# A change to a kernel

A Trainium2 kernel in raw Bass. Each change is traced through the code before it is run; then its result is given, and at the end why.

## The inputs

From the reference program:

~~~python
kernel_name = 'mk_xattn_ffn_d2_seqx_r4_84fd2f'
~~~

The reference program's inputs, by name, type and shape:

~~~text
x: float32 [8, 256, 256]
ctx_1024: float32 [8, 256, 256]
L0_xattn_ifgate_w: float32 [16, 768]
L0_xattn_ifgate_b: float32 [16]
L0_xattn_outnorm_w: float32 [256]
L0_ffn_w1: float32 [1024, 256]
L0_ffn_b1: float32 [1024]
L0_ffn_w2: float32 [256, 1024]
L0_ffn_b2: float32 [256]
L1_ffn_Wg: float32 [256, 8]
L1_ffn_bg: float32 [8]
L1_ffn_W1: float32 [8, 256, 1024]
L1_ffn_b1: float32 [8, 1024]
L1_ffn_W2: float32 [8, 1024, 256]
L1_ffn_b2: float32 [8, 256]
~~~

## The kernel

This version passes the check below. Parts that the changes do not touch are left out, as marked.

~~~python
import math
import numpy as np
import concourse.bass as bass
from concourse import mybir
from contextlib import ExitStack
F32, BF16, I32 = mybir.dt.float32, mybir.dt.bfloat16, mybir.dt.int32
ALU = mybir.AluOpType
ACT = mybir.ActivationFunctionType
AX = mybir.AxisListType
P = 128
B, S, D = 8, 256, 256
T = B * S
NT = T // P
TB = S // P
NC = D // P
NH, DH = 8, 32
NBH = B * NH
VH = DH + 1
VA = NH * VH
F0 = 1024
# ... lines 21 to 27 stand in the diff
LOG_FORGET = float(np.log(np.float32(1.0 - 1e-7)))
MAGIC = 1.5 * 2.0 ** 23
CAP = 15.0
LOWEST = -3.0e38
GT = 512
NG = T // GT
SW = S + P
HG = 4
VG = HG * VH
SPLIT_PIECES = 4
# ... lines 38 to 44 stand in the diff
    def __call__(self, ins):
        self.n += 1
        ins.then_inc(self.sem, 1)
        self.eng.wait_ge(self.sem, self.base + self.n)
    def enter(self):
        self.entry = self.base + self.n
    def loop(self, it, steps):
        self.base, self.n = self.entry + it * steps, 0
    def passed(self, steps):
        assert self.n == steps, (self.n, steps)
    def leave(self, its, steps):
        self.base, self.n = self.entry + its * steps, 0
class Space:
    def __init__(self, *pools):
        self.pools = [[p, 0, p.shape[1]] for p in pools]
    def cut(self, *shape, dt=F32, pool=None):
        n = int(np.prod(shape[1:]))
        words = (n + 1) // 2 if dt == BF16 else n
        for k, entry in enumerate(self.pools):
            view, at, size = entry
            if at + words <= size and pool in (None, k):
                entry[1] += words
                v = view[0:shape[0], at:at + words]
                break
        else:
            raise AssertionError(("no room", shape, [(a, s) for _, a, s in self.pools]))
        if dt != F32:
            v = v.bitcast(dt)
        if len(shape) > 2:
            names = "abcd"[:len(shape) - 1]
            v = v.rearrange(f"p ({' '.join(names)}) -> p {' '.join(names)}",
                            **{names[k]: shape[k + 1] for k in range(len(names) - 1)})
        return v
def row(view, i):
    v = view[:, bass.ds(i, 1)]
    if len(v.shape) == 3:
        return v.rearrange("p a n -> p (a n)")
    return v.rearrange("p a m n -> p (a m) n") if len(v.shape) == 4 else v
def tile_of(view, i):
    return view[:, i] if isinstance(i, int) else row(view, i)
def col_of(mv, i):
    return tile_of(mv, i)[:, 0:1]
def cell(v, i):
    return v[:, i:i + 1] if isinstance(i, int) else v[:, bass.ds(i, 1)]
def flat(v):
    return v.rearrange("p a n -> p (a n)") if len(v.shape) == 3 else v.rearrange("p a b n -> p (a b n)")
def wide(v, n):
    return v.unsqueeze(len(v.shape)).broadcast_to([*v.shape, n])
def program(nc, A, out):
    cx = ExitStack()
    with cx:
        def sb(name, shape, dt=F32):
            return cx.enter_context(nc.sbuf_tensor(name, shape, dt))
        x_all = sb("x_all", [P, NT, D])
        vaug_t = sb("vaug", [P, NT * VA])
# ... lines 100 to 106 stand in the diff
        identb = sb("identb", [P, P], BF16)
        ones_f = sb("ones_f", [P, P])
        stats = sb("stats", [P, NT, 6])
        mv = sb("mv", [P, NT, 2])
        veps = sb("veps", [P, NT])
        rstd = sb("rstd", [P, NT])
        rr = sb("rr", [P, NT])
        mhalf = sb("mhalf", [P, NT * NH])
        vaug = vaug_t[:, :].rearrange("p (k n) -> p k n", k=NT)
        w2v = w2pair[:, :].rearrange("p (a e n) -> p a e n", a=2, e=E)
        w2hi, w2lo = w2v[:, 0], w2v[:, 1]
        scratch = w2pair[:, :].bitcast(F32)
        region, aux, vaug_flat = region_t[:, :], aux_t[:, :], vaug_t[:, :]
        row_buf = nc.dram_tensor("row_buf", [NBLK * BLK, 2 * D], BF16, kind="Internal").ap()
        y_buf = nc.dram_tensor("y_buf", [NBLK * BLK, D], F32, kind="Internal").ap()
        w_in = cx.enter_context(nc.semaphore("w_in"))
        w_split = cx.enter_context(nc.semaphore("w_split"))
        w_chain = cx.enter_context(nc.semaphore("w_chain"))
        zero_in = cx.enter_context(nc.semaphore("zero_in"))
        passed_gate = cx.enter_context(nc.semaphore("passed_gate"))
        def gate(pool):
            pool.sem_inc(passed_gate, 1)
        def layer_stats(dve, chain, var_ready):
            for i in range(NT):
# ... lines 131 to 135 left out
            dve.tensor_scalar(veps[:, :], mv[:, :, 1], LN_EPS, None, ALU.add).then_inc(var_ready, 1)
        def split_piece(pool, n, k, hi, lo):
# ... lines 138 to 140 left out
            w = slice(k * NC * FE // SPLIT_PIECES, (k + 1) * NC * FE // SPLIT_PIECES)
            pool.tensor_copy(hi[:, w], wstage[:, w]).then_inc(w_chain, 1)
            pool.wait_ge(w_chain, n * SPLIT_PIECES + k + 1)
            last = pool.tensor_tensor(lo[:, w], wstage[:, w], hi[:, w], ALU.subtract)
            if k == SPLIT_PIECES - 1:
                last.then_inc(w_split, 1)
        def load_w(sp, n):
            if not isinstance(n, int) or n:
                sp.wait_ge(w_split, n)
            sp.dma_start(wstage[:, :], A["wall"][bass.ds(n, 1)].rearrange("a p n -> p (a n)")).then_inc(w_in, 16)
        space = Space(scratch, aux)
# ... lines 152 to 165 left out
        with ExitStack() as c:
            sem = lambda n: c.enter_context(nc.semaphore("g_" + n))
            x_in = [sem(f"x_in{q}") for q in range(NQT)]
# ... lines 169 to 171 left out
            zb_ready, xn_ready, tp_ready, qt_ready, pre_ready = sem("zb_ready"), sem("xn_ready"), sem("tp_ready"), sem("qt_ready"), sem("pre_ready")
# ... lines 173 to 175 left out
            tpp = c.enter_context(nc.psum_tensor("tpp", [P, 2, NC, QT * P], F32))
            gp = c.enter_context(nc.psum_tensor("gp", [P, 512], F32))
            selp = c.enter_context(nc.psum_tensor("selp", [P, 2, 2, S], F32))
            tabp = c.enter_context(nc.psum_tensor("tabp", [P, 512], F32))
# ... lines 180 to 190 left out
            h = slice(0, NBH)
            with nc.Block() as block:
                @block.sync
                def _(sp):
                    xv = A["x"].rearrange("(k p) d -> p k d", p=P)
                    for q in range(NQT):
                        sp.dma_start(x_all[:, QT * q:QT * q + QT, :], xv[:, QT * q:QT * q + QT, :]).then_inc(x_in[q], 16)
                    for k in range(NT):
                        sp.dma_start(vaug[:, k, :].rearrange("p (h c) -> p h c", h=NH)[:, :, 0:DH],
                                     A["ctx"][k * P:(k + 1) * P, :].rearrange("p (h c) -> p h c", h=NH)).then_inc(ctx_in, 16)
                    load_w(sp, 0)
                    sp.wait_ge(const_ready, 1)
                    nz = NBLK * BT // NZ
                    assert nz * NZ == NBLK * BT
                    for z in range(NZ):
                        sp.dma_start(row_buf[z * nz * P:(z + 1) * nz * P, :].rearrange("(k p) n -> p k n", p=P),
                                     zeros.bitcast(BF16).unsqueeze(1).broadcast_to([P, nz, 2 * D])).then_inc(zero_in, 16)
                    sp.wait_ge(ctx_in, 16 * NT)
                @block.gpsimd
                def _(pool):
                    chain = Chain(pool, chp)
                    def root(q):
                        n = slice(QT * q, QT * q + QT)
# ... lines 214 to 221 left out
                    pool.tensor_copy(identb[:, :], ident[:, :]).then_inc(made, 1)
# ... lines 223 to 241 left out
                    pool.tensor_copy(heads, pick.unsqueeze(2).broadcast_to([P, NH, P]))
# ... lines 243 to 251 left out
                    chain(pool.tensor_tensor(br[h], bb[h], bparts[h, 0], ALU.subtract))
                    chain(pool.tensor_copy(bparts[h, 1], br[h]))
                    pool.tensor_tensor(bparts[h, 2], br[h], bparts[h, 1], ALU.subtract).then_inc(bp_ready, 1)
                @block.tensor
                def _(pe):
                    pe.wait_ge(made, 1)
                    pe.wait_ge(zb_ready, 1)
                    def window(cc, b):
                        return Z[:, cc, 56 - NH * b:56 - NH * b + P]
                    for half in range(2):
                        pe.wait_ge(kt_in[half], 16)
                        for b in range(4 * half, 4 * half + 4):
                            for cc in range(NC):
                                pe.matmul(gp[:, 0:S], window(NC + cc, b), kT[:, cc, b * S:(b + 1) * S], start=(b == 0 and cc == 0), stop=False)
                    def gates(q):
                        pe.wait_ge(qt_ready, q + 1)
                        for b in range(2 * q, 2 * q + 2):
                            for cc in range(NC):
                                last = pe.matmul(gp[:, 0:S], window(cc, b), qT[:, cc, b * S:(b + 1) * S], start=False,
                                                 stop=(b == B - 1 and cc == NC - 1))
                        return last
                    for q in range(NQT):
# ... lines 274 to 276 left out
                        for cc in range(NC):
                            for t in range(QT):
                                last = pe.transpose(tpp[:, q % 2, cc, t * P:(t + 1) * P], xn[:, q % 2, t, cc * P:(cc + 1) * P], ident[:, :])
                        last.then_inc(tp_ready, 1)
# ... lines 281 to 299 left out
                def _(dve):
# ... lines 301 to 303 left out
                    for gate_, at in ((0, 56), (1, 120)):
                        n = slice(gate_ * NH, gate_ * NH + NH)
                        dve.tensor_copy(Z[:, 0:NC, at:at + NH], wif[:, 0:NC, n])
                        dve.tensor_tensor(Z[:, NC:2 * NC, at:at + NH], wif[:, NC:2 * NC, n], wif[:, 2 * NC:3 * NC, n], ALU.add)
                    dve.tensor_scalar(ifb, ifb, 1.0 / CAP, None, ALU.mult)
                    dve.tensor_scalar(gain, gain, 1.0, None, ALU.add).then_inc(zb_ready, 1)
                    def normalize(q):
                        dve.wait_ge(rstd_ready, q + 1)
                        if q >= 2:
                            dve.wait_ge(tp_ready, q - 1)
                        for t in range(QT):
                            i = QT * q + t
                            last = dve.tensor_scalar(xn[:, q % 2, t, :], x_all[:, i, :], mv[:, i, 0:1], rstd[:, i:i + 1],
                                                     ALU.subtract, ALU.mult)
                        last.then_inc(xn_ready, 1)
                    for q in range(NQT):
                        dve.wait_ge(x_in[q], 16)
# ... lines 321 to 326 left out
                        n = slice(QT * q, QT * q + QT)
                        dve.tensor_scalar(veps[:, n], mv[:, n, 1], LN_EPS, None, ALU.add).then_inc(var_ready, 1)
# ... lines 329 to 334 left out
                    dve.scalar_tensor_tensor(bb[h], th[h], CAP, L[h], ALU.mult, ALU.add).then_inc(b_ready, 1)
# ... lines 336 to 338 left out
                    dve.tensor_tensor(mr[h], L[h], M[h], ALU.subtract).then_inc(m_ready, 1)
# ... lines 340 to 343 left out
                    dve.tensor_tensor(mparts[h, 2], nM[h], mparts[h, 1], ALU.subtract).then_inc(mp_ready, 1)
# ... lines 345 to 351 left out
                def _(act):
                    chain = Chain(act, cha)
                    act.dma_start(wif, A["ifwT"].rearrange("(c p) n -> p c n", p=P)).then_inc(small_in, 16)
                    act.dma_start(ifb, A["ifb"]).then_inc(small_in, 16)
                    act.dma_start(gain, A["outnorm"].partition_broadcast(P)).then_inc(small_in, 16)
# ... lines 357 to 360 left out
                    for q in range(NQT):
                        n = slice(q * QT * P, (q + 1) * QT * P)
                        act.wait_ge(tp_ready, q + 1)
                        act.activation(qT[:, 0, n], tpp[:, q % 2, 0, :], ACT.Copy)
                        act.activation(qT[:, 1, n], tpp[:, q % 2, 1, :], ACT.Copy).then_inc(qt_ready, 1)
# ... lines 366 to 369 left out
                    act.activation(soft[h], ex[h], ACT.Ln, bias=1.0).then_inc(lg_ready, 1)
# ... lines 371 to 375 left out
                    act.activation(tab[h, S + P:2 * S], M[h, P:S], ACT.Exp, bias=M[h, P - 1:P], scale=-1.0).then_inc(tab_ready, 1)
                    act.wait_ge(selm_ready, 1)
                    chain(act.activation(PM, selp[:, 0, :, :], ACT.Copy))
        with ExitStack() as c:
            sem = lambda n: c.enter_context(nc.semaphore("m_" + n))
# ... lines 381 to 399 left out
            NU = 4
            UN = B * NU
            BANK = (1, 0, 1, 1)
            with nc.Block() as block:
# ... lines 404 to 408 left out
                def _(pe):
# ... lines 410 to 424 left out
                    def decay(n):
                        b, i, g = n // NU, n % NU // 2, n % 2
                        at, rows, hb = BANK[n % NU], slice(32 * (b % 4), 32 * (b % 4) + 32), b // 4
# ... lines 428 to 472 left out
                def _(act):
# ... lines 474 to 483 left out
                    for n in range(UN):
# ... lines 485 to 487 left out
                        act.activation(flat(ew[:, n % 2]), argp[:, BANK[n % NU], :], ACT.Exp).then_inc(exp_done, 1)
# ... lines 489 to 494 left out
                def _(pool):
# ... lines 496 to 502 left out
                    def residual(b):
# ... lines 504 to 506 left out
                        pool.tensor_tensor(xs, xs, yb[:, b % 2], ALU.add).then_inc(y_used, 1)
# ... lines 508 to 524 left out
                def _(dve):
                    chain = Chain(dve, ch)
                    def diagonal(b):
# ... lines 528 to 530 left out
                        dve.tensor_tensor(sbd[:, b % 2], argp[:, 0, 0:NC * VG].rearrange("p (g n) -> p g n", g=NC),
                                          flat(blk).unsqueeze(1).broadcast_to([P, NC, VG]), ALU.mult).then_inc(st_read, 1)
# ... lines 533 to 542 left out
                    def joined(b):
                        dve.wait_ge(pv_done, NU * b + 4)
                        dve.wait_ge(o_read, b + 1)
                        dve.tensor_tensor(pva[:, b % 2, 1, :], pvp[:, 1, 0:VA], ofar, ALU.add).then_inc(pv1_read, 1)
# ... lines 547 to 556 left out
                    def normed(b):
# ... lines 558 to 561 left out
                        dve.tensor_scalar(rs, ms, 1.0 / DH, 1e-6, ALU.mult, ALU.add).then_inc(ms_ready, 1)
# ... lines 563 to 589 left out
        space = Space(aux, region)
# ... lines 591 to 593 left out
        b2bc = space.cut(P, D)
        mw = space.cut(P, 2)
        with ExitStack() as c:
            sem = lambda n: c.enter_context(nc.semaphore("q_" + n))
            wq_in, b_in, ch, chp = sem("wq_in"), sem("b_in"), sem("dve_chain"), sem("pool_chain")
# ... lines 599 to 609 left out
            with nc.Block() as block:
                @block.sync
                def _(sp):
                    sp.dma_start(raw1.rearrange("p (c f) -> p c f", c=NC), A["w1T"].rearrange("(c p) f -> p c f", p=P)).then_inc(wq_in, 16)
                    sp.dma_start(raw2.rearrange("p (c f) -> p c f", c=NF0), A["w2T"].rearrange("(c p) f -> p c f", p=P)).then_inc(wq_in, 16)
                    sp.dma_start(b1bc, A["b1"].partition_broadcast(P)).then_inc(b_in, 16)
                    sp.dma_start(b2bc, A["b2"].partition_broadcast(P)).then_inc(b_in, 16)
                    sp.wait_ge(b_in, 32)
# ... lines 618 to 631 left out
                def _(dve):
# ... lines 633 to 636 left out
                    dve.tensor_reduce(asum[:, 1:2], raw2, AX.X, ALU.add, apply_absolute_value=True).then_inc(sum_ready, 1)
# ... lines 638 to 640 left out
                    dve.tensor_scalar(v2, v2, 1e-5, None, ALU.add).then_inc(v2_ready, 1)
# ... lines 642 to 648 left out
        with ExitStack() as c:
            sem = lambda n: c.enter_context(nc.semaphore("f_" + n))
            ch, q_ready, tq_ready, qt_ready, h_ready = sem("dve_chain"), sem("q_ready"), sem("tq_ready"), sem("qt_ready"), sem("h_ready")
# ... lines 652 to 655 left out
            hp = c.enter_context(nc.psum_tensor("hp", [P, F0], F32))
            t2p = c.enter_context(nc.psum_tensor("t2p", [P, NF0, P], BF16))
            yp = c.enter_context(nc.psum_tensor("yp", [P, D], F32))
# ... lines 659 to 683 left out
            with nc.Block() as block:
# ... lines 685 to 689 left out
                def _(pool):
                    def body(j, u, first, second, third):
# ... lines 692 to 698 left out
                        pool.tensor_scalar(hb[:, v], hb[:, v], sm2[:, v, 5:6], MAGIC, ALU.mult, ALU.add).then_inc(t_ready, 1)
# ... lines 700 to 710 left out
                def _(pe):
                    def body(j, u, first, second, third):
                        if first:
# ... lines 714 to 724 left out
                            last.then_inc(h_ready, 1)
# ... lines 726 to 737 left out
                def _(act):
                    def body(j, u, first, second, third):
                        if first:
# ... lines 741 to 743 left out
                            act.activation(hb[:, u], hb[:, u], ACT.Gelu).then_inc(g_ready, 1)
# ... lines 745 to 751 left out
                def _(dve):
                    chain = Chain(dve, ch)
                    def body(j, u, first, second, third):
                        v = 1 - u
                        if first:
# ... lines 757 to 765 left out
                            dve.tensor_scalar(qb[:, u], xb[:, u], MAGIC, None, ALU.subtract).then_inc(q_ready, 1)
                        if second:
                            w = sm2[:, v]
                            dve.wait_ge(ssq_ready, j)
                            dve.tensor_scalar(w[:, 0:1], w[:, 8:9], 1.0 / F0, 1e-5, ALU.mult, ALU.add).then_inc(ms_ready, 1)
# ... lines 771 to 782 left out
                        if first:
                            dve.wait_ge(h_ready, j + 1)
                            dve.scalar_tensor_tensor(hb[:, u], hp[:, :], sm1[:, u, 4:5], b1bc, ALU.mult, ALU.add).then_inc(hb_ready, 1)
                        if second:
                            dve.wait_ge(t_ready, j)
                            dve.tensor_scalar(q2b[:, v], hb[:, v], MAGIC, None, ALU.subtract).then_inc(q2_ready, 1)
                    run(dve, body, chain, 11)
        space = Space(aux, region)
        dmask = space.cut(P, SW)
        with ExitStack() as c:
            sem = lambda n: c.enter_context(nc.semaphore("n_" + n))
# ... lines 794 to 814 left out
        with ExitStack() as c:
            sem = lambda n: c.enter_context(nc.semaphore("l_" + n))
            ch, xc_ready, tp_ready, e_ready, y_ready = sem("dve_chain"), sem("xc_ready"), sem("tp_ready"), sem("e_ready"), sem("y_ready")
# ... lines 818 to 847 left out
            with nc.Block() as block:
                @block.sync
                def _(sp):
                    ctv = A["ctxT"].rearrange("(c p) t -> p c t", p=P)
                    def load(j, u):
                        sp.dma_start(kst[:, u].rearrange("p (c t) -> p c t", c=NC), ctv[:, :, bass.ds(j * S, S)]).then_inc(k_in[u], 16)
# ... lines 854 to 861 left out
                def _(dve):
                    chain = Chain(dve, ch)
                    def body(j, u, first, second):
# ... lines 865 to 881 left out
                        if second:
# ... lines 883 to 885 left out
                            for t in range(TB):
                                i = TB * (j - 1) + t
                                xt = tile_of(x_all, i).rearrange("p (h c) -> p h c", h=NH)
                                last = dve.scalar_tensor_tensor(xt, ops[:, t, 0:VA].rearrange("p (h c) -> p h c", h=NH)[:, :, 0:DH],
                                                                den[:, t:t + 1], xt, ALU.mult, ALU.add)
# ... lines 891 to 893 left out
                def _(act):
                    def body(j, u, first, second):
                        if not first:
                            return
                        if isinstance(j, int):
# ... lines 899 to 901 left out
                        if not isinstance(j, int) or j:
                            act.wait_ge(ph_ready, j)
                        act.activation(ex[:, H:2 * H], kst[:, u], ACT.Exp)
                        act.wait_ge(tp_ready, j + 1)
                        act.activation(ex[:, 0:H], flat(tp[:, :, :]), ACT.Exp).then_inc(e_ready, 1)
# ... lines 907 to 920 left out
                def _(pe):
                    def body(j, u, first, second):
                        if first:
# ... lines 924 to 926 left out
                            for t in range(TB):
                                for cc in range(NC):
                                    last = pe.transpose(tp[:, cc, t * P:(t + 1) * P], xc[:, t, cc * P:(cc + 1) * P], ident[:, :])
                            last.then_inc(tp_ready, 1)
                        if second:
# ... lines 932 to 935 left out
                            for cc in range(NC):
                                pe.matmul(sps[:, 0:S], kk[:, cc, 0:P], q[:, cc, :], start=(cc == 0), stop=(cc == NC - 1))
                            for cc in range(NC):
                                last = pe.matmul(sps[:, S:SW], kk[:, cc, P:S], q[:, cc, P:S], start=(cc == 0), stop=(cc == NC - 1))
# ... lines 940 to 947 left out
        space = Space(aux, vaug_flat)
        slot = [space.cut(P, NT, dt=I32) for _ in range(2)]
        wgt = [space.cut(P, NT) for _ in range(2)]
        block_e = space.cut(P, NBLK, dt=I32)
        b1T = space.cut(P, E * NF)
        routing_at = [p[1] for p in space.pools]
        with ExitStack() as c:
            sem = lambda n: c.enter_context(nc.semaphore("r_" + n))
            ch, chp, var_ready, rstd_ready, small_in = sem("dve_chain"), sem("pool_chain"), sem("var_ready"), sem("rstd_ready"), sem("small_in")
            xn_ready, tp_ready, xt_ready, l_ready, hi_ready, lo_ready, lg_read = (sem("xn_ready"), sem("tp_ready"), sem("xt_ready"), sem("l_ready"),
# ... lines 958 to 960 left out
            tp = c.enter_context(nc.psum_tensor("rtp", [P, NC, P], F32))
            lp = c.enter_context(nc.psum_tensor("rlp", [P, E], F32))
            rk = c.enter_context(nc.psum_tensor("rrk", [P, NT * E], F32))
            tot = c.enter_context(nc.psum_tensor("rtot", [P, E], F32))
            xs = space.cut(P, 2, D)
            xT = space.cut(P, 2, NC, P)
# ... lines 967 to 971 left out
            low = space.cut(P, E)
# ... lines 973 to 979 left out
            jj = space.cut(P, NBLK, E)
            jc = space.cut(P, NBLK, E)
            be = space.cut(P, NBLK)
            pos = space.cut(P, NT)
            with nc.Block() as block:
                @block.sync
                def _(sp):
                    sp.dma_start(wg, A["wg"].rearrange("(c p) e -> p c e", p=P)).then_inc(small_in, 16)
                    sp.dma_start(bg, A["bg"].partition_broadcast(P)).then_inc(small_in, 16)
                    sp.dma_start(b1T, A["eb1"]).then_inc(small_in, 16)
                    sp.wait_ge(small_in, 48)
                @block.gpsimd
                def _(pool):
# ... lines 993 to 997 left out
                    pool.iota(low, pattern=[[-1, E]], base=E, channel_multiplier=0, allow_small_or_imprecise_dtypes=True)
                    pool.iota(jj, pattern=[[1, NBLK], [0, E]], base=0, channel_multiplier=0, allow_small_or_imprecise_dtypes=True).then_inc(tri_ready, 1)
                    pool.wait_ge(var_ready, 1)
                    pool.tensor_tensor(rstd[:, :], veps[:, :], mhalf[:, 0:NT], ALU.pow).then_inc(rstd_ready, 1)
                    with pool.Fori(0, NT // 2) as k:
                        for u in range(2):
                            i = 2 * k + u
                            pool.wait_ge(hi_ready, i + 1)
                            pool.tensor_tensor(tile_of(packed, i)[:, D:2 * D], xs[:, u], tile_of(packed, i)[:, 0:D], ALU.subtract).then_inc(lo_ready, 1)
                    pool.wait_ge(lo_ready, NT + 1)
                    pool.wait_ge(slot_ready, 1)
                    pool.wait_ge(zero_in, 16 * NZ)
                    for i in range(NT):
                        for kx in range(2):
                            pool.indirect_dma_start(row_buf[:, :], bass.IndirectOffsetOnAxis(ap=slot[kx][:, i:i + 1], axis=0),
# ... lines 1013 to 1015 left out
                def _(act):
                    with act.Fori(0, NT // 2) as k:
                        for u in range(2):
# ... lines 1019 to 1021 left out
                            act.wait_ge(tp_ready, i + 1)
                            act.activation(xT[:, u], tp[:, :, :], ACT.Copy).then_inc(xt_ready, 1)
# ... lines 1024 to 1026 left out
                def _(pe):
                    pe.sem_inc(xt_ready, 1)
                    pe.sem_inc(lg_read, 1)
                    pe.wait_ge(small_in, 48)
                    with pe.Fori(0, NT // 2) as k:
                        for u in range(2):
                            i = 2 * k + u
                            pe.wait_ge(xn_ready, i + 1)
                            pe.wait_ge(xt_ready, i + 1)
                            for cc in range(NC):
                                last = pe.transpose(tp[:, cc, :], xs[:, u, cc * P:(cc + 1) * P], ident[:, :])
                            last.then_inc(tp_ready, 1)
                            pe.wait_ge(xt_ready, i + 2)
                            pe.wait_ge(lg_read, i + 1)
                            for cc in range(NC):
                                last = pe.matmul(lp[:, :], xT[:, u, cc, :], wg[:, cc, :], start=(cc == 0), stop=(cc == NC - 1))
# ... lines 1043 to 1045 left out
                    pe.matmul(rk[:, :], trib, flat(Cbf), start=True, stop=False)
                    pe.matmul(rk[:, :], oneb, flat(Cex), start=False, stop=True)
                    pe.matmul(tot[:, :], oneb, Cin, start=True, stop=True).then_inc(rank_ready, 1)
                @block.vector
                def _(dve):
                    chain = Chain(dve, ch)
                    layer_stats(dve, chain, var_ready)
                    dve.sem_inc(lo_ready, 1)
                    dve.wait_ge(small_in, 48)
                    dve.wait_ge(rstd_ready, 1)
                    with dve.Fori(0, NT // 2) as k:
                        for u in range(2):
# ... lines 1058 to 1060 left out
                            dve.tensor_scalar(xs[:, u], tile_of(x_all, i), col_of(mv, i), cell(rstd[:, :], i), ALU.subtract, ALU.mult).then_inc(xn_ready, 1)
                            dve.wait_ge(l_ready, i + 1)
                            dve.tensor_tensor(tile_of(lg, i), lp[:, :], bg, ALU.add).then_inc(lg_read, 1)
                    dve.wait_ge(lg_read, NT + 1)
                    dve.wait_ge(tri_ready, 1)
                    def choose(logits, top, onehot):
                        chain(dve.tensor_reduce(top, logits, AX.X, ALU.max))
                        chain(dve.tensor_tensor(eq, logits, wide(top, E), ALU.is_equal))
                        chain(dve.tensor_tensor(pri, eq, low.unsqueeze(1).broadcast_to([P, NT, E]), ALU.mult))
# ... lines 1070 to 1072 left out
                    chain(dve.scalar_tensor_tensor(lg2, A1, LOWEST, lg, ALU.mult, ALU.add))
                    choose(lg2, m2, A2)
                    dve.tensor_tensor(gap, m2, m1, ALU.subtract).then_inc(gap_ready, 1)
                    chain(dve.tensor_tensor(Cs, A1, A2, ALU.add))
                    chain(dve.tensor_copy(Cbf, Cs))
                    src, dst = Cs, Ca
                    step = 1
                    while step < NT:
                        dve.tensor_copy(dst[:, 0:step], src[:, 0:step])
                        chain(dve.tensor_tensor(dst[:, step:], src[:, step:], src[:, :NT - step], ALU.add))
                        src, dst = dst, (Cb if dst is Ca else Ca)
                        step *= 2
                    chain(dve.tensor_copy(Cin, src[:, NT - 1]))
                    dve.tensor_tensor(Cex, src, Cs, ALU.subtract).then_inc(c_ready, 1)
                    dve.wait_ge(ex_ready, 1)
                    chain(dve.tensor_scalar(g1, e2, 1.0, None, ALU.add))
                    chain(dve.reciprocal(wgt[0], g1))
                    chain(dve.tensor_tensor(wgt[1], e2, wgt[0], ALU.mult))
                    dve.wait_ge(rank_ready, 1)
                    chain(dve.tensor_scalar(cnt, tot[:, :], float(BLK - 1), 1.0 / BLK, ALU.add, ALU.mult))
                    chain(dve.tensor_scalar(nb, cnt, 0.5 / BLK - 0.5, MAGIC, ALU.add, ALU.add))
                    chain(dve.tensor_scalar(nb, nb, MAGIC, None, ALU.subtract))
                    src, dst = nb, na
                    step = 1
                    while step < E:
                        dve.tensor_copy(dst[:, 0:step], src[:, 0:step])
                        chain(dve.tensor_tensor(dst[:, step:], src[:, step:], src[:, :E - step], ALU.add))
                        src, dst = dst, (nb2 if dst is na else na)
                        step *= 2
                    ends = src
                    chain(dve.tensor_tensor(base, ends, nb, ALU.subtract))
                    chain(dve.tensor_tensor(jc, jj, ends.unsqueeze(1).broadcast_to([P, NBLK, E]), ALU.is_ge))
                    chain(dve.tensor_reduce(be, jc, AX.X, ALU.add))
                    chain(dve.tensor_scalar(block_e, be, float(E - 1), None, ALU.min))
                    chain(dve.tensor_scalar(base, base, float(BLK), None, ALU.mult))
                    chain(dve.tensor_tensor(R, rk[:, :].rearrange("p (k e) -> p k e", k=NT), base.unsqueeze(1).broadcast_to([P, NT, E]), ALU.add))
                    for kx, onehot in ((0, A1), (1, A2)):
                        chain(dve.tensor_tensor(tmp, R, onehot, ALU.mult))
                        chain(dve.tensor_reduce(pos, tmp, AX.X, ALU.add))
                        chain(dve.tensor_copy(slot[kx], pos))
                    dve.sem_inc(slot_ready, 1)
        with ExitStack() as c:
# ... lines 1115 to 1283 stand in the diff
            got, done, stored, ch = [sem(f"gathered{k}") for k in range(NGR)], sem("done"), sem("stored"), sem("dve_chain")
            space = Space(region, vaug_flat)
            yg = [[space.cut(P, D) for _ in range(2)] for _ in range(NT)]
            with nc.Block() as block:
                @block.gpsimd
                def _(pool):
                    for i in range(NT):
                        for kx in range(2):
                            pool.indirect_dma_start(yg[i][kx], None, y_buf[:, :],
                                                    bass.IndirectOffsetOnAxis(ap=slot[kx][:, i:i + 1], axis=0)).then_inc(got[i // GR], 16)
                    for k in range(NGR):
                        pool.wait_ge(got[k], 16 * 2 * GR)
                @block.vector
                def _(dve):
                    chain = Chain(dve, ch)
                    for g in range(NGR):
                        dve.wait_ge(got[g], 16 * 2 * GR)
                        for kx in range(2):
                            for i in range(g * GR, g * GR + GR):
                                last = dve.scalar_tensor_tensor(x_all[:, i], yg[i][kx], wgt[kx][:, i:i + 1], x_all[:, i], ALU.mult, ALU.add)
                            if kx == 0:
                                chain(last)
                        last.then_inc(done, 1)
# ... lines 1307 to 1313 left out
_SHAPES = {"x": (T, D), "ctx": (T, D), "ctxT": (D, T), "ifwT": (3 * D, 2 * NH), "ifb": (P, 1), "outnorm": (D,),
           "w1T": (D, F0), "w2T": (F0, D), "b1": (F0,), "b2": (D,), "wg": (D, E), "bg": (E,),
           "wall": (2 * E, P, NC * FE), "eb1": (P, E * NF), "eb2": (E * D,)}
def kernel(x, ctx_1024, L0_xattn_ifgate_w, L0_xattn_ifgate_b, L0_xattn_outnorm_w, L0_ffn_w1, L0_ffn_b1, L0_ffn_w2, L0_ffn_b2,
# ... lines 1318 to 1323 left out
    data = {
# ... lines 1325 to 1330 left out
        "wall": a(np.concatenate([np.asarray(L1_ffn_W1).reshape(E, NC, P, FE).transpose(0, 2, 1, 3).reshape(E, P, NC * FE),
                                  np.asarray(L1_ffn_W2).reshape(E, NF, P, D).transpose(0, 2, 1, 3).reshape(E, P, NF * D)])),
        "eb1": a(np.asarray(L1_ffn_b1).reshape(E, NF, P).transpose(2, 0, 1).reshape(P, E * NF)),
        "eb2": a(np.asarray(L1_ffn_b2).reshape(E * D)),
    }
    nc = bacc.Bacc("TRN2", target_bir_lowering=False, num_devices=1)
    A = {n: nc.dram_tensor(f"in_{n}", s, F32, kind="ExternalInput").ap() for n, s in _SHAPES.items()}
    out = nc.dram_tensor("out_x", (T, D), F32, kind="ExternalOutput").ap()
    program(nc, A, out)
    r = run_bass_kernel_spmd(nc, [{f"in_{n}": v for n, v in data.items()}], core_ids=[0])
    return r.results[0]["out_x"].reshape(B, S, D)
~~~

## The check

Each version is built for the chip and then run in the instruction-level simulator with its race detector on. The run must end, and the outputs must be finite and agree with the reference within bounds. A version can fail by a data race, a semaphore race, a deadlock, NaN or inf, wrong values, a read of memory that it has not written, or a refusal by the build. The simulator fills memory that was never written with NaN and refuses most reads of bytes that still belong to an earlier tile.

## Change 1, to the kernel above

~~~diff
--- before.py
+++ after.py
@@ -21,7 +21,7 @@
 NF0 = F0 // P
 E, FE = 8, 1024
 NF = FE // P
-BLK = 256
+BLK = 128
 BT = BLK // P
 NBLK = (2 * T + E * (BLK - 1)) // BLK
 LN_EPS = 1e-5
@@ -38,7 +38,7 @@
 NQT = 4
 QT = NT // NQT
 MASKED = -30000.0
-NZ = 2
+NZ = 3
 class Chain:
     def __init__(self, eng, sem):
         self.eng, self.sem, self.base, self.n, self.entry = eng, sem, 0, 0, 0
@@ -100,7 +100,14 @@
         region_t = sb("region", [P, NT * D])
         w1hi = sb("w1hi", [P, E, NC * FE], BF16)
         w1lo = sb("w1lo", [P, E, NC * FE], BF16)
+        w1_end = nc.sbuf_base
         w2pair = sb("w2pair", [P, 2 * E * NF * D], BF16)
+        w2_end = nc.sbuf_base
+        def windows(name, at, step, width, n):
+            return [nc.alloc_sbuf_tensor_at(f"{name}{k}", [P, (E - 1) * step + width], BF16, offset=at + 2 * width * k) for k in range(n)]
+        W1B, W2B = 2 * E * NC * FE, 2 * E * NF * D
+        w1win = [windows("w1hi_at", w1_end - 2 * W1B, NC * FE, P, NC * NF), windows("w1lo_at", w1_end - W1B, NC * FE, P, NC * NF)]
+        w2win = [windows("w2hi_at", w2_end - 2 * W2B, NF * D, D, NF), windows("w2lo_at", w2_end - W2B, NF * D, D, NF)]
         aux_t = sb("aux", [P, 4864])
         wstage = sb("wstage", [P, NC * FE])
         ident = sb("ident", [P, P])
@@ -1115,169 +1122,154 @@
             sem = lambda n: c.enter_context(nc.semaphore("e_" + n))
             tp_ready, xt_ready, gelu_done, hi_done, lo_done = sem("tp_ready"), sem("xt_ready"), sem("gelu_done"), sem("hi_done"), sem("lo_done")
             h_ready, m2_done, ys_ready, b_in = sem("h_ready"), sem("m2_done"), sem("ys_ready"), sem("b_in")
-            x_in, y_out = [sem("x_in0"), sem("x_in1")], [sem("y_out0"), sem("y_out1")]
+            NX, NY = 4, 3
+            x_in, y_out = [sem(f"x_in{u}") for u in range(NX)], [sem(f"y_out{u}") for u in range(NY)]
             space = Space(aux, vaug_flat, region, wstage[:, :])
             space.pools[0][1], space.pools[1][1] = routing_at[0], 0
-            xg = space.cut(P, 2, BT * 2 * D, dt=BF16, pool=0)
-            xT = space.cut(P, 2, 4, BLK, dt=BF16, pool=0)
-            ys = space.cut(P, 2, BT * D, pool=0)
+            xg = space.cut(P, NX, 2 * D, dt=BF16, pool=0)
+            xT = space.cut(P, 2, NC, 2, BLK, dt=BF16, pool=0)
+            ys = space.cut(P, NY, D, pool=0)
             hf = space.cut(P, 2, NF * BLK, pool=2)
-            hhi = space.cut(P, 2, NF * BLK, dt=BF16, pool=1)
-            hlo = space.cut(P, 2, NF * BLK, dt=BF16, pool=1)
-            b2bc = space.cut(P, E * D, pool=3)
-            tpp = c.enter_context(nc.psum_tensor("etp", [P, 4, BLK], BF16))
-            hp = c.enter_context(nc.psum_tensor("ehp", [P, NF, BLK], F32))
-            yp = c.enter_context(nc.psum_tensor("eyp", [P, 2, BT * D], F32))
-            NQ, FQ = 4, NF // 4
-            HB = FQ * BLK
-            assert NBLK % 2 == 1
+            hhi = space.cut(P, 3, NF * BLK, dt=BF16, pool=1)
+            hlo = space.cut(P, 3, NF * BLK, dt=BF16, pool=1)
+            b2bc = space.cut(P, E, D, pool=3)
+            tpp = c.enter_context(nc.psum_tensor("etp", [P, NC, 2, BLK], BF16))
+            hp = c.enter_context(nc.psum_tensor("ehp", [P, 2, NF, BLK], F32))
+            yp = c.enter_context(nc.psum_tensor("eyp", [P, 2, 512], F32))
+            FH = NF // 2
+            HB = FH * BLK
             with nc.Block() as block:
                 @block.sync
                 def _(sp):
-                    sp.dma_start(b2bc, A["eb2"].partition_broadcast(P)).then_inc(b_in, 16)
-                    def load(j, u):
-                        sp.dma_start(xg[:, u].rearrange("p (t n) -> p t n", t=BT),
-                                     row_buf[bass.ds(j * BLK, BLK), :].rearrange("(t p) n -> p t n", p=P)).then_inc(x_in[u], 16)
-                    def store(i, v):
-                        sp.wait_ge(ys_ready, i + 2)
-                        sp.dma_start(y_buf[bass.ds(i * BLK, BLK), :].rearrange("(t p) n -> p t n", p=P),
-                                     ys[:, v].rearrange("p (t n) -> p t n", t=BT)).then_inc(y_out[v], 16)
-                    load(0, 0)
-                    load(1, 1)
-                    sp.wait_ge(tp_ready, 1)
-                    load(2, 0)
-                    with sp.Fori(0, (NBLK - 3) // 2) as k:
-                        for u in range(2):
-                            j = 2 * k + 1 + u
-                            sp.wait_ge(tp_ready, j + 1)
-                            load(j + 2, 1 - u)
-                            store(j - 1, u)
+                    def load(j):
+                        if j >= NX:
+                            sp.wait_ge(tp_ready, j - NX + 1)
+                        sp.dma_start(xg[:, j % NX], row_buf[j * BLK:(j + 1) * BLK, :]).then_inc(x_in[j % NX], 16)
+                    def store(i):
+                        sp.wait_ge(ys_ready, i + 1)
+                        sp.dma_start(y_buf[i * BLK:(i + 1) * BLK, :], ys[:, i % NY]).then_inc(y_out[i % NY], 16)
+                    load(0)
+                    load(1)
+                    sp.dma_start(b2bc.rearrange("p e n -> p (e n)"), A["eb2"].partition_broadcast(P)).then_inc(b_in, 16)
+                    load(2)
+                    for j in range(NBLK):
+                        if j + 3 < NBLK:
+                            load(j + 3)
+                        if j >= 3:
+                            store(j - 3)
                     for i in range(NBLK - 3, NBLK):
-                        store(i, i % 2)
-                    sp.wait_ge(y_out[0], 16 * ((NBLK + 1) // 2) + 16)
-                    sp.wait_ge(y_out[1], 16 * (NBLK // 2) + 16)
+                        store(i)
+                    for v in range(NY):
+                        sp.wait_ge(y_out[v], 16 * len(range(v, NBLK, NY)))
                 @block.tensor
                 def _(pe):
-                    pe.sem_inc(m2_done, 2)
-                    def transposes(j, u, nth):
-                        pe.wait_ge(x_in[u], 16 * nth + 16)
-                        if not isinstance(j, int) or j:
+                    def transposes(j):
+                        pe.wait_ge(x_in[j % NX], 16 * (j // NX) + 16)
+                        if j:
                             pe.wait_ge(xt_ready, j)
-                        for part in range(2):
-                            for cc in range(NC):
-                                for t in range(BT):
-                                    c0 = t * 2 * D + part * D + cc * P
-                                    last = pe.transpose(tpp[:, part * NC + cc, t * P:(t + 1) * P], xg[:, u, c0:c0 + P], identb[:, :])
+                        for cc in range(NC):
+                            for part in range(2):
+                                c0 = part * D + cc * P
+                                last = pe.transpose(tpp[:, cc, part, :], xg[:, j % NX, c0:c0 + P], identb[:, :])
                         last.then_inc(tp_ready, 1)
-                    def matrix(w, e, at, n):
-                        return w[:, bass.ds(e, 1), at:at + n].rearrange("p a n -> p (a n)")
+                    def w1(part, e, k):
+                        return w1win[part][k][:, bass.ds(e * (NC * FE), P)]
+                    def w2(part, e, k):
+                        return w2win[part][k][:, bass.ds(e * (NF * D), D)]
                     def expert(j):
-                        return pe.value_load(cell(block_e[0:1, :], j), min_val=0, max_val=E - 1)
-                    def first_product(j, u, peeled=False):
-                        e = expert(j)
+                        return pe.value_load(block_e[0:1, j:j + 1], min_val=0, max_val=E - 1)
+                    def first_product(j, e):
                         pe.wait_ge(xt_ready, j + 1)
                         for f in range(NF):
-                            if f % FQ == 0 and not peeled:
-                                pe.wait_ge(gelu_done, (j - 1) * NQ + f // FQ + 1)
-                            n = 0
+                            if f % FH == 0 and j >= 2:
+                                pe.wait_ge(gelu_done, 2 * (j - 2) + f // FH + 1)
                             for cc in range(NC):
-                                hi_w, lo_w = matrix(w1hi, e, cc * FE + f * P, P), matrix(w1lo, e, cc * FE + f * P, P)
-                                for w, part in ((hi_w, 0), (hi_w, 1), (lo_w, 0)):
-                                    last = pe.matmul(hp[:, f, :], w, xT[:, u, part * NC + cc, :], start=(n == 0), stop=(n == 3 * NC - 1))
-                                    n += 1
-                            if f % FQ == FQ - 1:
+                                for n, (part, xpart) in enumerate(((0, 0), (0, 1), (1, 0))):
+                                    last = pe.matmul(hp[:, j % 2, f, :], w1(part, e, cc * NF + f), xT[:, j % 2, cc, xpart, :],
+                                                     start=(cc == 0 and n == 0), stop=(cc == NC - 1 and n == 2))
+                            if f % FH == FH - 1:
                                 last.then_inc(h_ready, 1)
-                    def second_product(i, v):
-                        e = expert(i)
-                        pe.wait_ge(lo_done, NQ * i + 3 * NQ)
-                        pe.wait_ge(ys_ready, i + 1)
-                        for t in range(BT):
-                            n = 0
-                            for f in range(NF):
-                                c0 = f * BLK + t * P
-                                hi_w, lo_w = matrix(w2hi, e, f * D, D), matrix(w2lo, e, f * D, D)
-                                for hpart, w in ((hhi, hi_w), (hhi, lo_w), (hlo, hi_w)):
-                                    last = pe.matmul(yp[:, v, t * D:(t + 1) * D], hpart[:, v, c0:c0 + P], w, start=(n == 0), stop=(n == 3 * NF - 1))
-                                    n += 1
+                    def second_product(i, e):
+                        if i >= 2:
+                            pe.wait_ge(ys_ready, i - 1)
+                        n = 0
+                        for f in range(NF):
+                            if f % FH == 0:
+                                pe.wait_ge(lo_done, 2 * i + f // FH + 1)
+                            c0 = f * BLK
+                            hi_w, lo_w = w2(0, e, f), w2(1, e, f)
+                            for hpart, w in ((hhi, hi_w), (hlo, hi_w), (hhi, lo_w)):
+                                last = pe.matmul(yp[:, i % 2, 0:D], hpart[:, i % 3, c0:c0 + P], w, start=(n == 0), stop=(n == 3 * NF - 1))
+                                n += 1
                         last.then_inc(m2_done, 1)
-                    transposes(0, 0, 0)
-                    first_product(0, 0, peeled=True)
-                    transposes(1, 1, 0)
-                    with pe.Fori(0, (NBLK - 3) // 2) as k:
-                        for u in range(2):
-                            j = 2 * k + 1 + u
-                            first_product(j, 1 - u)
-                            transposes(j + 1, u, k + 1)
-                            second_product(j - 1, u)
-                    first_product(NBLK - 2, 1)
-                    transposes(NBLK - 1, 0, (NBLK - 1) // 2)
-                    second_product(NBLK - 3, 0)
-                    first_product(NBLK - 1, 0)
-                    second_product(NBLK - 2, 1)
-                    second_product(NBLK - 1, 0)
-                def passes(eng, fn):
-                    with eng.Fori(0, (NBLK - 1) // 2) as k:
-                        for u in range(2):
-                            fn(2 * k + u, u)
-                    fn(NBLK - 1, 0)
+                    e = {}
+                    transposes(0)
+                    e[0] = expert(0)
+                    transposes(1)
+                    for j in range(NBLK + 2):
+                        if j < NBLK:
+                            first_product(j, e[j])
+                        if j + 2 < NBLK:
+                            transposes(j + 2)
+                        if j + 1 < NBLK:
+                            e[j + 1] = expert(j + 1)
+                        if j >= 2:
+                            second_product(j - 2, e.pop(j - 2))
                 @block.scalar
                 def _(act):
-                    def gelu(j, u):
-                        e = act.value_load(cell(block_e[0:1, :], j), min_val=0, max_val=E - 1)
-                        for q in range(NQ):
-                            act.wait_ge(h_ready, NQ * j + q + 1)
-                            act.wait_ge(lo_done, NQ * j + q + 1)
-                            for f in range(FQ * q, FQ * q + FQ):
-                                last = act.activation(hf[:, u, f * BLK:(f + 1) * BLK], hp[:, f, :], ACT.Gelu,
+                    def gelu(j):
+                        e = act.value_load(block_e[0:1, j:j + 1], min_val=0, max_val=E - 1)
+                        for q in range(2):
+                            act.wait_ge(h_ready, 2 * j + q + 1)
+                            if j >= 2:
+                                act.wait_ge(lo_done, 2 * (j - 2) + q + 1)
+                            for f in range(FH * q, FH * q + FH):
+                                last = act.activation(hf[:, j % 2, f * BLK:(f + 1) * BLK], hp[:, j % 2, f, :], ACT.Gelu,
                                                       bias=b1T[:, bass.ds(e * NF + f, 1)])
                             last.then_inc(gelu_done, 1)
-                    passes(act, gelu)
+                    for j in range(NBLK):
+                        gelu(j)
                 @block.gpsimd
                 def _(pool):
-                    def high(j, u):
-                        pool.wait_ge(m2_done, j + 1)
-                        for q in range(NQ):
-                            pool.wait_ge(gelu_done, NQ * j + q + 1)
+                    def high(j):
+                        if j >= 3:
+                            pool.wait_ge(m2_done, j - 2)
+                        for q in range(2):
+                            n = slice(q * HB, (q + 1) * HB)
+                            pool.wait_ge(gelu_done, 2 * j + q + 1)
                             gate(pool)
-                            pool.tensor_copy(hhi[:, u, q * HB:(q + 1) * HB], hf[:, u, q * HB:(q + 1) * HB]).then_inc(hi_done, 1)
-                    passes(pool, high)
+                            pool.tensor_copy(hhi[:, j % 3, n], hf[:, j % 2, n]).then_inc(hi_done, 1)
+                    for j in range(NBLK):
+                        high(j)
                 @block.vector
                 def _(dve):
-                    dve.sem_inc(ys_ready, 1)
-                    dve.sem_inc(y_out[0], 16)
-                    dve.sem_inc(y_out[1], 16)
-                    dve.sem_inc(lo_done, 2 * NQ)
+                    def evacuate(j):
+                        dve.wait_ge(tp_ready, j + 1)
+                        if j >= 2:
+                            dve.wait_ge(h_ready, 2 * (j - 2) + 2)
+                        dve.tensor_copy(xT[:, j % 2], tpp[:, :, :, :]).then_inc(xt_ready, 1)
+                    def low(j):
+                        for q in range(2):
+                            n = slice(q * HB, (q + 1) * HB)
+                            dve.wait_ge(hi_done, 2 * j + q + 1)
+                            dve.tensor_tensor(hlo[:, j % 3, n], hf[:, j % 2, n], hhi[:, j % 3, n], ALU.subtract).then_inc(lo_done, 1)
+                    def result(i):
+                        e = dve.value_load(block_e[0:1, i:i + 1], min_val=0, max_val=E - 1)
+                        dve.wait_ge(m2_done, i + 1)
+                        if i >= NY:
+                            dve.wait_ge(y_out[i % NY], 16 * (i // NY))
+                        dve.tensor_tensor(ys[:, i % NY], yp[:, i % 2, 0:D], b2bc[:, bass.ds(e, 1)].rearrange("p a n -> p (a n)"),
+                                          ALU.add).then_inc(ys_ready, 1)
+                    evacuate(0)
+                    evacuate(1)
                     dve.wait_ge(b_in, 16)
-                    def evacuate(j, u):
-                        dve.wait_ge(tp_ready, j + 1)
-                        dve.tensor_copy(xT[:, u], tpp[:, :, :]).then_inc(xt_ready, 1)
-                    def low(j, u):
-                        for q in range(NQ):
-                            n = slice(q * HB, (q + 1) * HB)
-                            dve.wait_ge(hi_done, NQ * j + q + 1)
-                            dve.tensor_tensor(hlo[:, u, n], hf[:, u, n], hhi[:, u, n], ALU.subtract).then_inc(lo_done, 1)
-                    def result(i, v, nth):
-                        e = dve.value_load(cell(block_e[0:1, :], i), min_val=0, max_val=E - 1)
-                        dve.wait_ge(m2_done, i + 3)
-                        dve.wait_ge(y_out[v], 16 * nth + 16)
-                        bias = b2bc.rearrange("p (e n) -> p e n", e=E)[:, bass.ds(e, 1)].broadcast_to([P, BT, D])
-                        dve.tensor_tensor(ys[:, v].rearrange("p (t n) -> p t n", t=BT), yp[:, v].rearrange("p (t n) -> p t n", t=BT),
-                                          bias, ALU.add).then_inc(ys_ready, 1)
-                    evacuate(0, 0)
-                    low(0, 0)
-                    evacuate(1, 1)
-                    with dve.Fori(0, (NBLK - 3) // 2) as k:
-                        for u in range(2):
-                            j = 2 * k + 1 + u
-                            low(j, 1 - u)
-                            evacuate(j + 1, u)
-                            result(j - 1, u, k)
-                    low(NBLK - 2, 1)
-                    evacuate(NBLK - 1, 0)
-                    result(NBLK - 3, 0, (NBLK - 3) // 2)
-                    low(NBLK - 1, 0)
-                    result(NBLK - 2, 1, (NBLK - 2) // 2)
-                    result(NBLK - 1, 0, (NBLK - 1) // 2)
+                    for j in range(NBLK + 3):
+                        if j >= 3:
+                            result(j - 3)
+                        if 1 <= j <= NBLK:
+                            low(j - 1)
+                        if j + 2 < NBLK:
+                            evacuate(j + 2)
         with ExitStack() as c:
             NGR, GR = 4, NT // 4
             sem = lambda n: c.enter_context(nc.semaphore("o_" + n))
~~~

### Trace

1. The diff, in order.
   - `BLK` goes from 256 to 128, so `BT` = 1. `NBLK` = (4096 + 8·127)//128 = 39, where it was 23. `NZ` becomes 3.
   - `w1win` and `w2win` are added: address aliases over `w1hi`, `w1lo` and `w2pair`, placed from `nc.sbuf_base`.
   - Expert stage buffers: `xg` has 4 slots, `xT` 2, `ys` 3, `hf` 2, `hhi`/`hlo` 3, and `b2bc` lies in `wstage`. In PSUM, `tpp` is 1 KiB, `hp` 8 KiB and `yp` 4 KiB.
   - Semaphores: four `x_in`, three `y_out`, no priming increments. All loops are unrolled Python, and the order on SP, PE and DVE is new.

2. Do 39 blocks hold every routing? The worst case is (4096 + 8·127)/128 = 39.9, and a sum of whole blocks is at most 39. The rounding of `nb` for count = 128k + r: `cnt` = k + (r+127)/128, then −0.5 + 0.0039 and a round by `MAGIC`. For r = 0, k + 0.992 − 0.496 = k + 0.496 gives k. For r = 1, k + 1 − 0.496 gives k + 1. Both are right. Zero fill: `nz` = 39//3 = 13 and 13·3 = 39, so the assert holds, and the pool waits for `16 * NZ`. Unused tail blocks read zeros, and their expert is clipped to 7.

3. Room. The routing stage grows by 16 + 2·128 + 16 words; its other cuts are partly left out, but 9088 words are available. Expert stage, aux: `routing_at[0]` = 16+16+16+16+39+64 = 167; plus 1024 (`xg`), 512 (`xT`), 768 (`ys`) = 2471 of 4864. vaug: 1536 + 1536 = 3072 of 4224. region: 2048 of 4096. wstage: 8·256 = 2048 of 2048, which `at + words <= size` allows. `b2bc` was already in that pool, with the same size.

4. Do the windows name the right bytes? `W1B` = 2·8·2048 = 32768, exactly one of `w1hi`/`w1lo`, so `w1_end - 2 * W1B` is the start of `w1hi`. Window k = cc·8 + f starts 256·k bytes in, which is column cc·1024 + f·128. The last one, k = 15, ends at 3840 + 2·(7·2048+128) = 32768. For w2, k = 7 gives 3584 + 2·(14336+256) = 32768, and `W2B` separates the a = 0 and a = 1 halves. `ds(e*2048, P)` with e ≤ 7 ends at the window's last element. The bytes are written under the old names by the weight split, in stages before this block. The windows reserve nothing provided that allocation at an offset does not move the base; no printed line contradicts that.

5. PSUM. `tpp` 2·2·128·2 = 1024 B, `hp` 2·8·128·4 = 8192 B, `yp` 2·2048 B. With each tensor on its own banks that is 1 + 4 + 2 = 7 of 8. Could `hp` begin 1024 B into `tpp`'s bank? Then PE writes `hp` while DVE reads `tpp`, a bank conflict under the Trainium skill's PSUM page. The old `tpp` filled a whole bank, so this packing is new. The allocator's rounding is not printed, so this stays a risk. With bank starts, each half of `hp[:, u]` (4·512 B) is one bank and each `yp` slot another. Within a bank the groups f run one after another, so `start` clears only bits of finished groups, as that page requires.

6. SP and `xg`. load(4) waits `tp_ready` ≥ 1, which is transposes(0); load(38) waits 35, transposes(34), the same slot 2. PE waits `x_in[j % 4]` at 16·(j//4)+16: j = 5 gives 32 on `x_in[1]`. Two loads never share a semaphore in flight, since load(j) follows transposes(j−4), which itself waited for the earlier load.

7. `tpp` and `xT`. transposes(j) waits `xt_ready` ≥ j, so evacuate(j−1) has read `tpp`. evacuate(2) waits `tp_ready` 3 and `h_ready` 2, so first_product(0) is finished with slot 0. The order (cc, part, BLK) is the same in `tpp` and `xT`, and the products (0,0), (0,1), (1,0) are hi·hi, hi·lo, lo·hi. Output [128,128], weights [128,128], moving [128,128] are legal.

8. `hp`, `hf`, `hhi`, `hlo`. first_product(2) waits `gelu_done` 1 then 2 before its halves: gelu(0)'s halves. gelu(2) waits `lo_done` 1, 2; low(0) followed high(0) through `hi_done`, so both readers of `hf` slot 0 are finished. high(3) waits `m2_done` ≥ 1, so second_product(0) has read slot 0 of both. low(3) waits `hi_done` 7, which follows that. second_product(i) waits `lo_done` 2i+1 and 2i+2, covering hi transitively.

9. `yp`, `ys`. second_product(2) waits `ys_ready` 1: result(0) has read bank 0. result(3) waits `y_out[0]` ≥ 16: store(0). store(3) then increments to 32 only after `ys_ready` 4, so no wait can be met by the wrong store. The final waits are 13·16 = 208 per slot, 39/3 stores each. `b_in` 16 is waited for before any result; `b2bc[:, ds(e,1)]` reshaped is [128,256], like `yp[:, v, 0:D]`, with only one PSUM input.

10. Is there a cycle? PE pass j needs evacuate(j) and evacuate(j+1), low(j−2) and result(j−4). DVE issues these in passes j−2, j−1, j−1 and j−1. DVE pass j needs second_product(j−3) (PE pass j−1), first_product(j−1) with its gelu and high, and transposes(j+2) plus h of block j (PE pass j). So PE pass j needs DVE only up to j−1. high(j−1) needs second_product(j−4), PE pass j−2. SP at j waits `tp_ready` j, PE pass j−3, before store(j−3); result(j) is only needed three stores later. At the start, evacuate(1) needs transposes(1), which needs `xt_ready` 1 from evacuate(0). At the end, PE passes 39 and 40 issue second_product(37) and (38), DVE pass 39 issues low(38), passes 40 and 41 issue results 37 and 38. No cycle appears.

11. The dropped priming: `sem_inc` of `ys_ready`, `y_out`, `lo_done` and `m2_done` went together with their offsets, and every first use now sits behind an `if`. Live expert values on PE are e[j−2] to e[j+1], four, and the window bases share one product e·2048.

12. Weighing. No printed line yields a certain fault. The riskiest accesses are the aliased weight reads, closed by the byte sums of step 4, and PE's `hp` writes next to DVE's `tpp` reads, free of a bank conflict only if tensors begin on banks. The reuse of `hhi` slot 0 is closed by `pool.wait_ge(m2_done, j - 2)`. The forecast is a pass, with a bank conflict as the main alternative.

Verdict before the run: it passes the check (chance of passing: 77 in 100).

### Result

The version read memory that it had not written, or went out of bounds.

~~~text
RuntimeError: Attempt to read data for sbuf tensor w1hi_at0_49 (id: 12) accessed memory that's potentially conflicting with
  - w1hi (line 97, 
~~~

## Trying a fix

Step 4 shows that the windows name the right bytes and were written under the old names; the message faults exactly that aliasing. Reading `w1hi_at0_49` conflicts with `w1hi`, a separate tensor holding the same bytes; the text is cut after `line 97, `. `w1lo` and both `w2` window lists carry the same slip, so every read must go through its owner.

~~~diff
--- before.py
+++ after.py
@@ -101,12 +101,5 @@
         w1hi = sb("w1hi", [P, E, NC * FE], BF16)
         w1lo = sb("w1lo", [P, E, NC * FE], BF16)
-        w1_end = nc.sbuf_base
         w2pair = sb("w2pair", [P, 2 * E * NF * D], BF16)
-        w2_end = nc.sbuf_base
-        def windows(name, at, step, width, n):
-            return [nc.alloc_sbuf_tensor_at(f"{name}{k}", [P, (E - 1) * step + width], BF16, offset=at + 2 * width * k) for k in range(n)]
-        W1B, W2B = 2 * E * NC * FE, 2 * E * NF * D
-        w1win = [windows("w1hi_at", w1_end - 2 * W1B, NC * FE, P, NC * NF), windows("w1lo_at", w1_end - W1B, NC * FE, P, NC * NF)]
-        w2win = [windows("w2hi_at", w2_end - 2 * W2B, NF * D, D, NF), windows("w2lo_at", w2_end - W2B, NF * D, D, NF)]
         aux_t = sb("aux", [P, 4864])
         wstage = sb("wstage", [P, NC * FE])
@@ -1173,8 +1166,10 @@
                                 last = pe.transpose(tpp[:, cc, part, :], xg[:, j % NX, c0:c0 + P], identb[:, :])
                         last.then_inc(tp_ready, 1)
+                    def matrix(w, e, at, n):
+                        return w[:, bass.ds(e, 1), at:at + n].rearrange("p a n -> p (a n)")
                     def w1(part, e, k):
-                        return w1win[part][k][:, bass.ds(e * (NC * FE), P)]
+                        return matrix((w1hi, w1lo)[part], e, k * P, P)
                     def w2(part, e, k):
-                        return w2win[part][k][:, bass.ds(e * (NF * D), D)]
+                        return matrix((w2hi, w2lo)[part], e, k * D, D)
                     def expert(j):
                         return pe.value_load(block_e[0:1, j:j + 1], min_val=0, max_val=E - 1)
@@ -1190,5 +1185,6 @@
                             if f % FH == FH - 1:
                                 last.then_inc(h_ready, 1)
-                    def second_product(i, e):
+                    def second_product(i):
+                        e = expert(i)
                         if i >= 2:
                             pe.wait_ge(ys_ready, i - 1)
@@ -1209,5 +1205,5 @@
                     for j in range(NBLK + 2):
                         if j < NBLK:
-                            first_product(j, e[j])
+                            first_product(j, e.pop(j))
                         if j + 2 < NBLK:
                             transposes(j + 2)
@@ -1215,5 +1211,5 @@
                             e[j + 1] = expert(j + 1)
                         if j >= 2:
-                            second_product(j - 2, e.pop(j - 2))
+                            second_product(j - 2)
                 @block.scalar
                 def _(act):
~~~

All weight reads now name `w1hi`, `w1lo` or `w2pair`, with the indexing of the passing version, so no alias remains. The windows' shared product goes, and column constants enter the addresses, which may cost registers in the unrolled code. Reloading the expert in `second_product`, as before the change, shortens those lifetimes. PSUM packing and the new buffer order were perhaps not reached yet and remain the other risk. Chance of passing: 80 in 100.

The patched version passed the check.

The run confirms that reads through `w1hi`, `w1lo` and `w2pair` pass the check; the patched version was not run on a chip. The patch only quiets the check: by the byte sums of step 4 the matmuls read the same weight bytes as through the windows. It gives up the windows, whose addresses needed no column constant added to the expert's term, and through the reload in `second_product` also the expert value shared by both products. That the shared product goes, as the try says, is not shown: the expert's step is 2048 elements in both forms, and the lowering of the addresses is not printed. That reload was not tested alone, so whether register lifetimes need it is not proven. No other printed place needs mending.

## Why change 1 failed

The check's text decides: it refuses most reads of bytes that still belong to an earlier tile, whatever they hold. Before the change, `matrix(w, e, at, n)` sliced `w1hi`, `w1lo`, `w2hi` and `w2lo`, which are the owners or views of them, so each read carried the owner's name.

By the byte sums a chip would fetch the same weight bytes either way, so only the checker objects. Not run on a chip.

The trace in hindsight. Step 4 went wrong. It asked whether the windows name the right bytes, and its sums are correct. It then noted that the bytes "are written under the old names" and passed on, as if equal addresses made a legal read. `w1hi`, `w1lo` and `w2pair` are entered on `cx` and remain allocated through the whole program, while the windows are separate tensors placed over them. The windows being separate tensors whose bytes the weight split wrote under the old names, together with the check's rule on most reads of bytes that still belong to an earlier tile, points to the refusal before any run. Step 12 counted the aliased reads among the riskiest accesses, then closed them by "the byte sums of step 4", which speak of addresses and not of ownership. Its sentence that no printed line yields a certain fault is therefore false for this check.

Step 5's suspicion about `tpp` and `hp` sharing a bank is not this fault. The patched version has the same three PSUM tensors and passed with the race detector on, so the simulator reported no such conflict; that settles nothing about the chip.

To carry over. When a change reads an allocated tensor's bytes through a second tensor placed at the same offset, check whose name owns them under the checker's rule as well as whether the addresses agree; a view or bitcast of the owner keeps the ownership.
